# A change to a kernel

A Trainium2 kernel in raw Bass for eight cores. Each change is traced through the code before it is run; then its result is given, and at the end why.

## The inputs

From the reference program:

~~~python
kernel_name = 'mk_decoder_postln_d1_seqx_r8_95b9ea'
~~~

The reference program's inputs, by name, type and shape, before any split over the cores:

~~~text
x: float32 [16, 56, 256]
ctx_2048: float32 [16, 1500, 256]
mask_BxS2_ik0: int32 [16, 1500]
L0_attn_Wq: float32 [256, 256]
L0_attn_bq: float32 [256]
L0_attn_Wk: float32 [256, 128]
L0_attn_bk: float32 [128]
L0_attn_Wv: float32 [256, 128]
L0_attn_bv: float32 [128]
L0_attn_Wo: float32 [256, 256]
L0_attn_bo: float32 [256]
L0_attn_Wr: float32 [256, 16]
L0_attn_br: float32 [16]
L0_xattn_Wq: float32 [256, 256]
L0_xattn_bq: float32 [256]
L0_xattn_Wk: float32 [256, 256]
L0_xattn_bk: float32 [256]
L0_xattn_Wv: float32 [256, 256]
L0_xattn_bv: float32 [256]
L0_xattn_Wo: float32 [256, 256]
L0_xattn_bo: float32 [256]
L0_xattn_ln_gamma: float32 [256]
L0_xattn_ln_beta: float32 [256]
L0_xattn_residual_scale: float32 []
L0_ffn_weight_up: float32 [1024, 256]
L0_ffn_weight_down: float32 [256, 1024]
L0_ffn_norm_weight: float32 [256]
L0_ffn_gamma: float32 [256]
~~~

## The kernel

This version passes the check below. Parts that the changes do not touch are left out, as marked.

~~~python
from contextlib import ExitStack
import numpy as np
import concourse.bass as bass
from concourse import mybir
F32 = mybir.dt.float32
F32R = mybir.dt.float32r
BF16 = mybir.dt.bfloat16
I32 = mybir.dt.int32
ALU = mybir.AluOpType
ACT = mybir.ActivationFunctionType
AX = mybir.AxisListType
CORES = 8
BATCH, SEQ, D = 16, 56, 256
B = BATCH // CORES
CTX = 1500
NH, HD = 16, 16
NKV = 8
HID = 1024
SLOT = 64
KD = D // 128
HB = HID // 128
HG = 4
HN = HID // HG
CT = 125
NT = CTX // CT
NCH = 3
CH = CTX // NCH
TPC = NT // NCH
CHUNKS = B * NCH
PIECES = 2 + TPC
QUAD = 4 * SEQ
PAIR = 2 * SEQ
HQ = 2 * QUAD
RING = 4
PR = 5
CR = 3
CS = 4
WP = 4
FIRST = 4
TURN_AT, SCORE_AT, PROBS_AT = 8, 12, 19
EXP_AT = 14
LATE = 6
BETWEEN = 3
MAGNITUDE_TILES = (0, 0, 0, 1, 1, 2, 2, 3)
SUMS_AT = 4
TERNARY_TILES = (6, 7, 8, 10, 11, 12, 14, 16)
FINISH_TILES = (17, 19)
WARM_FIRST, WARM_OUT, WARM_NORM = 8, 3, 23
SCALE = float(HD) ** -0.5
CLIP = 50.0
EXP_MAX = float(np.exp(np.float64(CLIP)))
EXP_MIN = float(np.exp(np.float64(-CLIP)))
NEG = -1e30
MAGIC = 1.5 * 2.0 ** 23
QB = 127.0
R_BQK, R_BO1, R_EARLY = 0, 384, 640
R_BO2, R_LNG, R_LNB, R_NW, R_FG, R_LATE = 0, 256, 512, 768, 1024, 1280
K_ID, K_D8, K_D4, K_D2, K_DJ, K_DH, K_COS, K_SIN = 0, 128, 136, 140, 142, 144, 160, 176
C_BV1, C_BQ2, C_BK2, C_BV2, C_BR, C_RS = 192, 194, 196, 198, 200, 201
C_HALF = 202
K_ALL = 204
W_QK, W_V, W_R, W_FIRST = 0, 384, 512, 544
def spread(ap, axis, n):
    ap = ap.unsqueeze(axis)
    shape = list(ap.shape)
    shape[axis] = n
    return ap.to_broadcast(shape)
def build(nc, x, xT, ctx_in, mask, w_first, w_o, w_q2, w_k2, w_v2, w_o2, w_up, w_down,
          rows_early, rows_late, consts, out):
    with ExitStack() as ctx:
        def sb(name, shape, dt=F32):
            return ctx.enter_context(nc.sbuf_tensor(name, shape, dt))
        def sem(name):
            return ctx.enter_context(nc.semaphore(name))
        SC = ctx.enter_context(nc.psum_tensor("SC", [128, 2, 2, 512], F32))
        A = [ctx.enter_context(nc.psum_tensor(f"A{i}", [128, 512], F32)) for i in range(2)]
        W = [ctx.enter_context(nc.psum_tensor(f"W{i}", [128, 512], F32)) for i in range(2)]
        ring = [W[0], W[1], A[0], A[1]]
        S = [SC[:, i // 2, i % 2, :] for i in range(4)]
        kc = sb("kc", [128, K_ALL])
        ident = kc[:, K_ID:K_ID + 128]
        d8 = kc[:, K_D8:K_D8 + 8]
        d4 = kc[:, K_D4:K_D4 + 4]
        dj = kc[:, K_DJ:K_DJ + 2]
        dh = kc[0:SLOT, K_DH:K_DH + 16]
        rl = sb("rl", [128, R_LATE])
        sgam, lng_rs = (rl[:, r:r + D] for r in (R_FG, R_LNG))
        ones = sb("ones", [128, 128])
        warm_w = sb("warm_w", [128, 128], BF16)
        ones_b = sb("ones_b", [128, SLOT], BF16)
        half = sb("half", [128, 1])
        neg_half = sb("neg_half", [128, 1])
        neg_magic = sb("neg_magic", [128, 1])
        wo2 = sb("wo2", [128, KD, D])
        wk = [sb(f"wk_{s}", [128, KD, D], F32R) for s in ("hi", "lo")]
# ... lines 96 to 99 left out
        wdn = sb("wdn", [128, HB, D], F32R)
        wsum = sb("wsum", [128, 2, WP])
        wscale = sb("wscale", [128, 2])
        wpos = sb("wpos", [128, 2])
        wneg = sb("wneg", [128, 2])
        nbr = sb("nbr", [128, 1])
        rs = sb("rs", [128, 1])
        rs2 = sb("rs2", [128, 1])
        mski = sb("mski", [CT, B * NT], I32)
        mscale = sb("mscale", [CT, B * NT])
        mbias = sb("mbias", [CT, B * NT])
# ... lines 111 to 117 left out
        kst = [sb(f"kst{b}", [128, KD, CTX]) for b in range(B)]
        v2 = [sb(f"v2_{b}", [128, NT, NH // 2, 4, HD]) for b in range(B)]
        wk_raw, wv_raw = (sb(f"w{c}_raw", [128, KD * D])[:, :] for c in "kv")
        with ExitStack() as lent:
            def early(name, shape, dt=F32):
                return lent.enter_context(nc.sbuf_tensor(name, shape, dt))
# ... lines 124 to 143 left out
            m8 = early("m8", [SLOT, 8])
            negm = early("negm", [SLOT, SEQ], BF16)
            drop = early("drop", [SLOT, NH, SEQ], BF16)
            st_max = early("st_max", [128, NH])
            st_sum = early("st_sum", [128, NH])
            st_rec = early("st_rec", [128, NH])
            stats1 = early("stats1", [128, 6])
            mv1 = early("mv1", [128, 2])
            eps1 = early("eps1", [128, 1])
            rstd1 = early("rstd1", [128, 1])
        pe4 = pe[:, :].rearrange("p (g j k) -> p g j k", g=NKV, j=2)[:, :, :, 0:SEQ]
        pe3 = pe[:, :].rearrange("p (h k) -> p h k", k=SLOT)[:, :, 0:SEQ]
        qbd = [sb(f"qbd{b}", [128, KD, 4, SEQ]) for b in range(B)]
        P = [sb(f"P{i}", [CT, 2 * HQ]) for i in range(PR)]
        swapped = sb("swapped", [128, KD, SEQ])
        rec = sb("rec", [128, KD, SEQ])
        num = sb("num", [128, KD, SEQ])
        small = sb("small", [128, 36])
        stats2, mv2, stats3, mv3, stats4, mv4 = (
            small[:, o:o + n] for o, n in ((0, 6), (6, 2), (8, 6), (14, 2), (16, 6), (22, 2)))
        eps, eps3, rstd, rstd3, root, scale3 = (small[:, 24 + i:25 + i] for i in range(6))
        umax, least, unit, quant, s5 = (small[:, 30 + i:31 + i] for i in range(5))
        rows = craw[:, 0, :, :].rearrange("p k n -> p (k n)")
        dl, x2 = (rows[:, D * i:D * i + D] for i in range(2))
        rows_2 = craw[:, 1, :, :].rearrange("p k n -> p (k n)")
# ... lines 169 to 201 left out
        w_means = sem("w_means")
# ... lines 203 to 250 left out
        k_ready = sem("k_ready")
        v_ready = sem("v_ready")
        qbd_ready = sem("qbd_ready")
        s2_ready = sem("s2_ready")
        p2_exp = sem("p2_exp")
# ... lines 256 to 275 left out
        hTlo_ready = sem("hTlo_ready")
        dn_ready = sem("dn_ready")
        y3_steps = sem("y3_steps")
        y3_ready = sem("y3_ready")
        VALUES = range(2, PIECES)
        ORDER = [(n, r) for n in (0, 1) for r in VALUES] + [(0, 0)] + [(n, r) for n in (2, 3) for r in VALUES]
        ORDER += [(0, 1)] + [(n, r) for n in (1, 2, 3) for r in range(2)]
        BEFORE = len(ORDER)
        ORDER += [(4, r) for r in VALUES] + [(4, 0), (4, 1), (5, 2), (5, 3), (5, 4), (5, 5), (5, 0), (5, 1)]
        RINGS = [i % RING for i in range(BEFORE + LATE)]
        RINGS += [(3, 0, 1)[i % 3] for i in range(len(ORDER) - len(RINGS))]
        def column(p):
            r, h, i = p // 4, p // 2 % 2, p % 2
            return 4 * h + 2 * r + i
        def between(t):
            first = BEFORE + LATE + 2 * t
            return first, min(first + 2, len(ORDER))
        def bank_of(i):
            return ring[RINGS[i]]
        def last_piece(ring_bank, end):
            return max((j for j in range(end) if RINGS[j] == ring_bank), default=None)
        def k_count(i):
            return sum(r < 2 for _, r in ORDER[:i + 1])
        def v_count(i):
            return sum(r >= 2 for _, r in ORDER[:i + 1])
        def hT_group(part, g):
            n = HB // HG
            return hT[part][:, n * g:n * g + n, :].rearrange("p k n -> p (k n)")
        def steps_with(t, tiles):
            return [step for step, tile in enumerate(tiles) if tile == t]
        def ternary_part(i, part):
            n = KD * HID // WP
            return (up_raw, down_raw)[i], slice(n * part, n * part + n)
        def at(n, r):
            return ORDER.index((n, r))
        def chunk_end(n):
            return max(at(n, r) for r in range(PIECES)) + 1
        block = ctx.enter_context(nc.Block())
        @block.sync
        def _(sp):
            def chunk(n):
                if n >= CR:
                    sp.wait_ge(clo_ready, n - CR + 1)
                sp.dma_start(craw[:, n % CR, :, :], ctx_in[n, :, :, :]).then_inc(c_in[n % CR], 16)
# ... lines 320 to 324 left out
            sp.dma_start(w1[:, :, W_V:W_FIRST], w_first[:, :, W_V:W_FIRST]).then_inc(w1_rest_in, 16)
            sp.dma_start(kc[:, :], consts).then_inc(const_in, 16)
            sp.dma_start(re[:, :], rows_early.partition_broadcast(128)).then_inc(re_in, 16)
            sp.dma_start(wk_raw, w_k2).then_inc(wk_in, 16)
# ... lines 329 to 344 left out
        def _(te):
# ... lines 346 to 424 left out
            products = ((0, 0), (1, 0), (0, 1))
            def bank_free(ring_bank, end=len(ORDER)):
                before = last_piece(ring_bank, end)
                if before is not None:
                    if ORDER[before][1] < 2:
                        te.wait_ge(k_ready, k_count(before))
                    else:
                        te.wait_ge(v_ready, v_count(before))
            def product(i, s):
# ... lines 434 to 436 left out
                if s == 0:
                    te.wait_ge(chi_ready, n + 1)
                if n == 0 and r in (0, 2) and s < 2:
                    te.wait_ge((whi_ready, wlo_ready)[s], 2 - r // 2)
                if ci == 1:
                    te.wait_ge(clo_ready, n + 1)
                c = (chi, clo)[ci]
                for k in range(KD):
                    first, last = s == 0 and k == 0, s == 2 and k == KD - 1
                    if r < 2:
                        mm = te.matmul(bank[:, 0:CH], wk[wi][:, k, 128 * r:128 * r + 128],
                                       c[:, n % CS, k, :], start=first, stop=last)
                    else:
                        mm = te.matmul(bank[0:CT, 0:D], c[:, n % CS, k, CT * (r - 2):CT * (r - 1)],
                                       wv[wi][:, k, :], start=first, stop=last)
                if s == 2:
                    mm.then_inc(piece_ready, 1)
            def piece(i):
                bank_free(RINGS[i], i)
                for s in range(3):
                    product(i, s)
            def pieces(first, last):
                for i in range(first, last):
                    piece(i)
            def scores(t):
                b, i = divmod(t, NT)
                if i % TPC == 0:
                    te.wait_ge(k_ready, max(k_count(at(b * NCH + i // TPC, r)) for r in range(2)))
                if t >= 2:
                    te.wait_ge(p2_exp, t - 1)
                if i == 0:
                    te.wait_ge(qbd_ready, b + 1)
                for r in range(KD):
                    for h in range(2):
                        rows_h = slice(64 * h, 64 * h + 64)
                        mm = te.matmul(SC[0:CT, t % 2, h, QUAD * r:QUAD * r + QUAD],
                                       kst[b][rows_h, r, CT * i:CT * i + CT], qbd[b][rows_h, r, :, :],
                                       start=r == 0, stop=r == KD - 1)
                mm.then_inc(s2_ready, 1)
            def weigh(t):
                b, i = divmod(t, NT)
                te.wait_ge(p2_clip, t + 1)
                if i == 0:
                    te.wait_ge(set_den, b + 1)
                    bank_free(RING - B + b)
                if i % TPC == 0:
                    te.wait_ge(v_ready, max(v_count(at(b * NCH + i // TPC, r)) for r in range(2, PIECES)))
                for k in range(KD):
                    for e in range(2):
                        for g in range(4):
                            p = 4 * k + g
                            c = PAIR * column(p) + SEQ * e
                            mm = te.matmul(A[b][32 * g:32 * g + 32, SEQ * (2 * k + e):SEQ * (2 * k + e) + SEQ],
                                           v2[b][0:CT, i, p, 2 * e:2 * e + 2, :], P[t % PR][:, c:c + SEQ],
                                           start=i == 0 and k == e == 0, stop=i == NT - 1 and k == e == 1)
                mm.then_inc(pv_done, 1)
            def out_bias():
                te.wait_ge(rl_in, 16)
                te.wait_ge(wo2_in, 16)
                te.wait_ge(num_steps, 2)
                te.matmul(A[0][:, 0:D], ones[0:1, :], rl[0:1, R_BO2:R_BO2 + D], start=True, stop=False)
            def out_project():
                te.wait_ge(o2_ready, B)
                for k in range(KD):
                    mm = te.matmul(A[0][:, 0:D], o2T[:, k, :], wo2[:, k, :], start=False, stop=k == KD - 1)
                mm.then_inc(d3_ready, 1)
            def keep_warm(bank, n):
                for _ in range(n):
                    te.matmul(bank[:, 0:512], warm_w[:, :], spread(warm_w[:, :], 1, 4), start=True, stop=True)
            te.wait_ge(set_warm, 1)
            keep_warm(S[0], WARM_FIRST)
# ... lines 508 to 520 left out
            pieces(20, 21)
            stage1(6)
            pieces(21, 23)
            stage1(7)
            pieces(23, 24)
            stage1(8)
            pieces(24, between(0)[0])
            scores(0)
            scores(1)
            for t in range(B * NT):
                if t < BETWEEN:
                    pieces(*between(t))
                if t + 2 < B * NT:
                    scores(t + 2)
                weigh(t)
                if t == SUMS_AT:
                    bank_free(1)
                    te.wait_ge(w_abs, 2 * WP)
                    te.matmul(W[1][:, 0:2 * WP], ones[:, :], wsum[:, :, :].rearrange("p i w -> p (i w)"),
                              start=True, stop=True).then_inc(w_sums, 1)
            out_bias()
            keep_warm(SC[:, 1, 0, :], WARM_OUT)
            out_project()
            keep_warm(SC[:, 1, 0, :], WARM_NORM)
            te.wait_ge(w_ternary, 2 * WP)
            te.wait_ge(xq_ready, 1)
            for k in range(KD):
                te.transpose(W[k][:, 0:128], xn[:, 128 * k:128 * k + 128], ident).then_inc(xqT_ready, 1)
            for g in range(HG):
                for k in range(KD):
                    if g == 0:
# ... lines 552 to 554 left out
            def turn(g):
                te.wait_ge(h_ready, g + 1)
                for k in range(HN // 128):
                    mm = te.transpose(turned[g][:, 128 * k:128 * k + 128], th[:, HN * g + 128 * k:HN * g + 128 * k + 128],
                                      ident)
                mm.then_inc(hT_ready, 1)
            def down(g, part):
                te.wait_ge((hThi_ready, hTlo_ready)[part], g + 1)
                for k in range(HB // HG * g, HB // HG * (g + 1)):
                    mm = te.matmul(W[1][:, 0:D], hT[part][:, k, :], wdn[:, k, :],
                                   start=part == 0 and k == 0, stop=part == 1 and k == HB - 1)
                return mm
# ... lines 567 to 576 left out
        def _(se):
            def split_weights(i):
                hi, r, arrived = ((wv[0], wv_raw, wv_in), (wk[0], wk_raw, wk_in))[i]
                se.wait_ge(arrived, 16)
                se.copy(hi[:, :, :].rearrange("p k n -> p (k n)"), r).then_inc(whi_ready, 1)
            def take_piece(i):
                n, r = ORDER[i]
                b, c = divmod(n, NCH)
                bank = bank_of(i)
                se.wait_ge(piece_ready, i + 1)
                if r < 2:
                    se.activation(kst[b][:, r, CH * c:CH * c + CH], bank[:, 0:CH], ACT.Identity,
                                  bias=kc[:, C_BK2 + r:C_BK2 + r + 1]).then_inc(k_ready, 1)
                else:
                    se.copy(v2[b][0:CT, TPC * c + r - 2, :, 0:4:3, :],
                            bank[0:CT, 0:D].rearrange("p (g e d) -> p g e d", e=2, d=HD)).then_inc(v_ready, 1)
            def take_pieces(first, last):
                for i in range(first, last):
                    take_piece(i)
            def split_high(n):
                se.wait_ge(c_in[n % CR], 16 * (n // CR) + 16)
                if n >= CS:
                    se.wait_ge(piece_ready, chunk_end(n - CS))
                se.wait_ge(chi_ready, n)
                se.copy(chi[:, n % CS, :, :], craw[:, n % CR, :, :]).then_inc(chi_ready, 1)
            def magnitudes(i, part):
                r, arrived = ((up_raw, up_in), (down_raw, down_in))[i]
                o = (wup, wdn)[i][:, :, :].rearrange("p k n -> p (k n)")
                n = KD * HID // WP
                cols = slice(n * part, n * part + n)
                se.wait_ge(arrived, 16)
                se.activation(o[:, cols], r[:, cols], ACT.Abs, accum_out=wsum[:, i, part:part + 1]).then_inc(w_abs, 1)
            def exponentials(t):
                se.wait_ge(s2_ready, t + 1)
                if t >= PR:
                    se.wait_ge(pv_done, t - PR + 1)
                se.activation(P[t % PR][:, :].rearrange("p (a n) -> p a n", a=2), SC[0:CT, t % 2, :, 0:HQ], ACT.Exp,
                              bias=mbias[:, t:t + 1], scale=mscale[:, t:t + 1]).then_inc(p2_exp, 1)
            split_weights(0)
            split_high(1)
            take_pieces(0, FIRST)
            se.wait_ge(set_cols, 2)
            se.wait_ge(route_ready, 1)
            se.activation(er[:, :], S[1][0:SLOT, 0:SLOT], ACT.Exp, bias=nbr[0:SLOT, :], scale=-1.0).then_inc(er_ready, 1)
            split_weights(1)
            split_high(2)
            take_pieces(FIRST, TURN_AT)
            se.wait_ge(qT_ready, 1)
            se.copy(qT[:, :, :].rearrange("p j n -> p (j n)"), S[0][:, 0:256]).then_inc(qT_copied, 1)
            take_pieces(TURN_AT, 8)
            split_high(3)
            take_pieces(8, EXP_AT)
            se.wait_ge(s1_sub, 2)
            se.activation(pe3, pe3, ACT.Exp, scale=SCALE).then_inc(p1_exp, 1)
            take_pieces(EXP_AT, PROBS_AT)
            se.wait_ge(pT_ready, 1)
            se.copy(pT[:, 0:4, :].rearrange("p g n -> p (g n)"), S[0]).then_inc(pTa_copied, 1)
            take_pieces(19, 20)
            se.wait_ge(oT_ready, 1)
            for j in range(2):
                se.activation(oT[:, j, :], S[0][:, 128 * j:128 * j + 128], ACT.Identity,
                              bias=kc[:, C_BV1 + j:C_BV1 + j + 1]).then_inc(oT_copied, 1)
            take_pieces(20, 21)
            split_high(4)
            take_pieces(21, 22)
            se.wait_ge(x1T_ready, 1)
            se.copy(x1T[:, :, :].rearrange("p j n -> p (j n)"), S[2][:, 0:256]).then_inc(x1T_copied, 1)
            take_pieces(22, 24)
            se.wait_ge(q2_ready, 1)
            for r in range(KD):
                se.activation(q2[:, r, :], S[3][:, 128 * r:128 * r + 128], ACT.Identity,
                              bias=kc[:, C_BQ2 + r:C_BQ2 + r + 1]).then_inc(q2_copied, 1)
            take_pieces(24, 26)
            split_high(5)
            take_pieces(26, between(0)[0])
            se.wait_ge(set_mask, 2)
            for t in range(B * NT):
                exponentials(t)
                if 1 <= t <= BETWEEN:
                    take_pieces(*between(t - 1))
                for step in steps_with(t, MAGNITUDE_TILES):
                    magnitudes(*divmod(step, WP))
            se.wait_ge(xqT_ready, 1)
            se.activation(xqT[:, 0, :], W[0][:, 0:128], ACT.Identity, bias=neg_magic[:, :]).then_inc(xqT_copied[0], 1)
            se.wait_ge(s5_ready, 1)
            for g in range(HG):
                se.wait_ge(up_ready, g + 1)
                se.activation(th[:, HN * g:HN * g + HN], S[g][:, 0:HN], ACT.Tanh, scale=s5).then_inc(tanh_ready, 1)
            for g in range(HG):
                se.wait_ge(hT_ready, g + 1)
                se.copy(hT_group(0, g), turned[g][:, 0:HN]).then_inc(hThi_ready, 1)
            se.wait_ge(y3_ready, 1)
            se.dma_start(out[1, :, :], y3[SLOT:SLOT + SEQ, :]).then_inc(y_out, 16)
        @block.gpsimd
        def _(ge):
            ge.memset(ones[:, :], 1.0).then_inc(set_ones, 1)
            ge.memset(ones_b[:, :], 1.0).then_inc(set_ones, 1)
            ge.memset(neg_half[:, :], -0.5).then_inc(set_ones, 1)
# ... lines 675 to 678 left out
            def split_weights(i):
                hi, lo, r = ((wv[0], wv[1], wv_raw), (wk[0], wk[1], wk_raw))[i]
                ge.wait_ge(whi_ready, i + 1)
                ge.tensor_tensor(lo[:, :, :].rearrange("p k n -> p (k n)"), r,
                                 hi[:, :, :].rearrange("p k n -> p (k n)").bitcast(F32), ALU.subtract)\
                  .then_inc(wlo_ready, 1)
            def split_low(n):
                ge.wait_ge(chi_ready, n + 1)
                ge.wait_ge(clo_ready, n)
                if n >= CS:
                    ge.wait_ge(piece_ready, chunk_end(n - CS))
                ge.tensor_tensor(clo[:, n % CS, :, :], craw[:, n % CR, :, :], chi[:, n % CS, :, :].bitcast(F32),
                                 ALU.subtract).then_inc(clo_ready, 1)
# ... lines 692 to 699 left out
            ge.wait_ge(x_in, 16)
            ge.tensor_tensor(xb[:, :], xt[:, :], re[:, R_BO1:R_BO1 + D], ALU.add).then_inc(xb_ready, 1)
            ge.wait_ge(set_ones, 4)
            ge.wait_ge(y1_eps, 1)
# ... lines 704 to 711 left out
        def _(ve):
            heads = "p (h d) -> p h d"
            def split(n):
                ve.wait_ge(c_in[n], 16)
                ve.tensor_copy(chi[:, n, :, :], craw[:, n, :, :]).then_inc(chi_ready, 1)
                ve.wait_ge(chi_ready, n + 1)
                ve.tensor_tensor(clo[:, n, :, :], craw[:, n, :, :], chi[:, n, :, :].bitcast(F32), ALU.subtract)\
                  .then_inc(clo_ready, 1)
            sig = [0]
            def sig_step(ins):
                sig[0] += 1
                ins.then_inc(sig_steps, 1)
            def sig_wait():
                ve.wait_ge(sig_steps, sig[0])
            def route(part):
                if part == 0:
                    ve.wait_ge(er_ready, 1)
                    sig_step(ve.tensor_scalar(er[:, :], er[:, :], 1.0, None, ALU.add))
                    sig_wait()
                    sig_step(ve.reciprocal(sg[0][:, 0:SEQ], er[:, 0:SEQ]))
                elif part <= 4:
                    now, nxt = sg[0 if part == 1 else 1 + part % 2], sg[1 + (part - 1) % 2]
                    sig_wait()
                    sig_step(ve.max(m8[:, :], now[:, :]))
                    sig_wait()
                    sig_step(ve.match_replace(nxt[:, :], m8[:, :], now[:, :], -1.0))
                else:
                    sig_wait()
                    ve.tensor_scalar(negm[:, :], sg[2][:, 0:SEQ], 0.0, NEG, ALU.is_ge, ALU.mult).then_inc(negm_ready, 1)
            def ternary(step):
                i, part = divmod(step, WP)
                r, cols = ternary_part(i, part)
                o = (wup, wdn)[i][:, :, :].rearrange("p k n -> p (k n)")[:, cols]
                below = o if i == 0 else o.bitcast(F32)
                if step == 0:
                    ve.wait_ge(w_bounds, 2)
                ve.tensor_scalar(o, r[:, cols], wneg[:, i:i + 1], None, ALU.is_lt).then_inc(w_below, 1)
                ve.wait_ge(w_below, step + 1)
                ve.scalar_tensor_tensor(o, r[:, cols], wpos[:, i:i + 1], below, ALU.is_gt, ALU.subtract)\
                  .then_inc(w_ternary, 1)
            def queries(b):
                src = q2[:, :, SLOT * b:SLOT * b + SEQ]
                ve.wait_ge(q2_copied, KD)
                ve.tensor_tensor(qbd[b][:, :, :, :], spread(src, 2, 4), spread(spread(d4, 1, KD), 3, SEQ), ALU.mult)\
                  .then_inc(qbd_ready, 1)
            ve.memset(warm_w[:, :], 1.0).then_inc(set_warm, 1)
            ve.memset(pe[:, :], 0.0).then_inc(set_zero, 1)
            ve.memset(o2T[:, :, :], 0.0).then_inc(set_zero, 1)
            ve.memset(sg[0][:, SEQ:SEQ + 4], 2.0).then_inc(set_zero, 1)
            split(0)
            ve.wait_ge(const_in, 16)
            ve.tensor_scalar(nbr[:, :], kc[:, C_BR:C_BR + 1], -1.0, None, ALU.mult).then_inc(set_cols, 1)
            ve.tensor_scalar(rs[:, :], kc[:, C_RS:C_RS + 1], 0.0, 0.3, ALU.max, ALU.min).then_inc(set_cols, 1)
            ve.wait_ge(re_in, 16)
            ve.wait_ge(qk_ready, 1)
            ve.tensor_tensor(qk[:, :], S[2][:, 0:384], re[:, R_BQK:R_BQK + 384], ALU.add).then_inc(qk_biased, 1)
            q3, r3 = (a[:, :].rearrange(heads, d=HD) for a in (qk, qkr))
            ve.wait_ge(qk_biased, 1)
            for o, i in ((slice(0, 8), slice(8, 16)), (slice(8, 16), slice(0, 8))):
                ve.tensor_tensor(r3[:, :, o], q3[:, :, i], spread(kc[:, K_SIN + o.start:K_SIN + o.stop], 1, 24),
                                 ALU.mult).then_inc(rope_sin, 1)
            ve.tensor_tensor(rcos[:, :].rearrange(heads, d=HD), q3, spread(kc[:, K_COS:K_COS + HD], 1, 24), ALU.mult)\
              .then_inc(rope_cos, 1)
            ve.wait_ge(rope_cos, 1)
            ve.wait_ge(rope_sin, 2)
            ve.tensor_tensor(qkr[:, :], qkr[:, :], rcos[:, :], ALU.add).then_inc(roped, 1)
            route(0)
            ve.wait_ge(set_zero, 3)
# ... lines 780 to 787 left out
            for b in range(B):
                ve.tensor_tensor(vbd[:, b, :, :].rearrange("p g (j d) -> p g j d", j=2),
                                 spread(S[3][:, 128 + 128 * b:256 + 128 * b].rearrange("p (g d) -> p g d", d=HD), 2, 2),
                                 spread(spread(dj, 2, HD), 1, NKV), ALU.mult).then_inc(vbd_ready, 1)
            for j in range(2):
                ve.wait_ge(s1_ready, j + 1)
                s3 = S[j][:, 0:NKV * SEQ].rearrange("p (g k) -> p g k", g=NKV)
                ve.tensor_reduce(st_max[:, 8 * j:8 * j + 8], s3, AX.X, ALU.max).then_inc(s1_max, 1)
                ve.wait_ge(s1_max, j + 1)
                ve.tensor_tensor(pe4[:, :, j, :], s3, spread(st_max[:, 8 * j:8 * j + 8], 2, SEQ), ALU.subtract)\
                  .then_inc(s1_sub, 1)
            ve.wait_ge(mask_in, 16)
            ve.tensor_scalar(mbias[:, :], mski[:, :], 0.5, None, ALU.is_gt).then_inc(set_mask, 1)
            ve.wait_ge(set_mask, 1)
            ve.tensor_scalar(mscale[:, :], mbias[:, :], SCALE, None, ALU.mult).then_inc(mask_read, 1)
            ve.wait_ge(mask_read, 1)
            ve.tensor_scalar(mbias[:, :], mbias[:, :], CLIP, -CLIP, ALU.mult, ALU.add).then_inc(set_mask, 1)
            ve.wait_ge(rl_in, 16)
            ve.wait_ge(set_cols, 2)
            ve.tensor_scalar(lng_rs, lng_rs, rs[:, :], None, ALU.mult).then_inc(gain_ready, 1)
            ve.tensor_tensor(rs2[:, :], rs[:, :], rs[:, :], ALU.mult).then_inc(gain_ready, 1)
            ve.wait_ge(p1_exp, 1)
            ve.tensor_reduce(st_sum[:, :], pe3, AX.X, ALU.add).then_inc(p1_sum, 1)
            ve.wait_ge(p1_sum, 1)
            ve.reciprocal(st_rec[:, :], st_sum[:, :]).then_inc(p1_rec, 1)
            ve.wait_ge(p1_rec, 1)
            ve.tensor_tensor(pe3, pe3, spread(st_rec[:, :], 2, SEQ), ALU.mult).then_inc(p1_norm, 1)
            ve.wait_ge(pT_ready, 2)
            ve.tensor_copy(pT[:, 4:8, :].rearrange("p g n -> p (g n)"), S[1]).then_inc(pTb_copied, 1)
            ve.wait_ge(o1_ready, 1)
            ve.wait_ge(xb_ready, 1)
            ve.tensor_tensor(y1, S[1][:, 0:D], xb[:, :], ALU.add).then_inc(y1_ready, 1)
            ve.wait_ge(y1_ready, 1)
            ve.bn_stats(stats1[:, :], y1).then_inc(y1_stats, 1)
            ve.wait_ge(y1_stats, 1)
            ve.bn_aggr(mv1[:, :], stats1[:, :]).then_inc(y1_aggr, 1)
            ve.wait_ge(y1_aggr, 1)
            ve.tensor_scalar(eps1[:, :], mv1[:, 1:2], 1e-5, None, ALU.add).then_inc(y1_eps, 1)
            ve.wait_ge(y1_rstd, 1)
            ve.tensor_scalar(x1[:, :], y1, mv1[:, 0:1], rstd1[:, :], ALU.subtract, ALU.mult).then_inc(y1_normed, 1)
            queries(0)
            queries(1)
            ve.wait_ge(y1_normed, 1)
            ve.tensor_tensor(x1b[:, :], x1[:, :], rl[:, R_LNB:R_LNB + D], ALU.add).then_inc(x1b_ready, 1)
            def finish(b, part):
                blocks = A[b][:, 0:2 * PAIR].rearrange("p (k e q) -> p e k q", k=KD, e=2)
                low, high = (kc[:, C_HALF + e:C_HALF + e + 1] for e in range(2))
                if part == 0:
                    ve.wait_ge(pv_done, NT * (b + 1))
                    ve.tensor_scalar(swapped[:, :, :], blocks[:, 1], low, None, ALU.mult).then_inc(den_steps, 1)
                    ve.wait_ge(den_steps, 4 * b + 1)
                    ve.scalar_tensor_tensor(swapped[:, :, :], blocks[:, 0], high, swapped[:, :, :],
                                            ALU.mult, ALU.add).then_inc(den_steps, 1)
                    ve.wait_ge(den_steps, 4 * b + 2)
                    ve.stream_shuffle(rec[:, :, :], swapped[:, :, :], [(i + HD) % 32 for i in range(32)])\
                      .then_inc(den_steps, 1)
                    ve.tensor_scalar(num[:, :, :], blocks[:, 0], low, None, ALU.mult).then_inc(num_steps, 1)
                else:
                    ve.wait_ge(den_steps, 4 * b + 3)
                    ve.reciprocal(rec[:, :, :], rec[:, :, :]).then_inc(den_steps, 1)
                    ve.wait_ge(num_steps, 3 * b + 1)
                    ve.scalar_tensor_tensor(num[:, :, :], blocks[:, 1], high, num[:, :, :], ALU.mult, ALU.add)\
                      .then_inc(num_steps, 1)
                    ve.wait_ge(den_steps, 4 * b + 4)
                    ve.wait_ge(num_steps, 3 * b + 2)
                    ve.tensor_tensor(num[:, :, :], num[:, :, :], rec[:, :, :], ALU.mult).then_inc(num_steps, 1)
                    ve.wait_ge(num_steps, 3 * b + 3)
                    ve.tensor_tensor(o2T[:, :, SLOT * b:SLOT * b + SEQ], num[:, :, :],
                                     spread(kc[:, C_BV2:C_BV2 + KD], 2, SEQ), ALU.add).then_inc(o2_ready, 1)
            for t in range(B * NT):
                b, i = divmod(t, NT)
                ve.wait_ge(p2_exp, t + 1)
                ve.tensor_scalar(P[t % PR][:, :], P[t % PR][:, :], EXP_MAX, EXP_MIN, ALU.min, ALU.max).then_inc(p2_clip, 1)
                if t == SUMS_AT + 1:
                    ve.wait_ge(w_sums, 1)
                    ve.tensor_reduce(wscale[:, :], W[1][:, 0:2 * WP].rearrange("p (i w) -> p i w", w=WP), AX.X, ALU.add)\
                      .then_inc(w_means, 1)
                    ve.wait_ge(w_means, 1)
                    ve.tensor_scalar(wscale[:, :], wscale[:, :], 1.0 / (D * HID), 1e-8, ALU.mult, ALU.max)\
                      .then_inc(w_means, 1)
                    ve.wait_ge(w_means, 2)
                    ve.tensor_scalar(wpos[:, :], wscale[:, :], 0.5, None, ALU.mult).then_inc(w_bounds, 1)
                    ve.tensor_scalar(wneg[:, :], wscale[:, :], -0.5, None, ALU.mult).then_inc(w_bounds, 1)
                    ve.tensor_scalar(sgam, sgam, wscale[:, 1:2], None, ALU.mult)\
                      .then_inc(sgam_ready, 1)
                for step in steps_with(t, TERNARY_TILES):
                    ternary(step)
                for part in steps_with(t, FINISH_TILES):
                    finish(0, part)
            for part in range(2):
                finish(1, part)
            steps = [0]
            def step(ins):
                steps[0] += 1
                ins.then_inc(t_steps, 1)
            def wait_steps():
                ve.wait_ge(t_steps, steps[0])
# ... lines 885 to 890 left out
            wait_steps()
            ve.tensor_scalar(eps, mv2[:, 1:2], rs2[:, :], 1e-5, ALU.mult, ALU.add).then_inc(eps_ready, 1)
            step(ve.scalar_tensor_tensor(dl, A[0][:, 0:D], mv2[:, 0:1], lng_rs, ALU.subtract, ALU.mult))
            wait_steps()
# ... lines 895 to 901 left out
            mean, var = mv3[:, 0:1], mv3[:, 1:2]
            ve.tensor_scalar(eps, var, 1.0 + 1e-6, 1e-11, ALU.mult, ALU.add).then_inc(eps_ready, 1)
            step(ve.scalar_tensor_tensor(xn, x2, mean, rl[:, R_NW:R_NW + D], ALU.subtract, ALU.mult))
            ve.tensor_scalar(eps3, var, 1e-5, None, ALU.add).then_inc(eps_ready, 1)
            wait_steps()
            step(ve.tensor_reduce(umax, xn, AX.X, ALU.max, apply_absolute_value=True))
# ... lines 908 to 913 left out
            wait_steps()
            ve.tensor_scalar(xn, xn, quant, MAGIC, ALU.mult, ALU.add).then_inc(xq_ready, 1)
            ve.wait_ge(sgam_ready, 1)
            ve.wait_ge(w_bounds, 2)
            ve.wait_ge(pow_done, 3)
            ve.tensor_scalar(s5, unit, scale3, wpos[:, 0:1], ALU.mult, ALU.mult).then_inc(s5_ready, 1)
            ve.wait_ge(xqT_ready, 2)
            ve.tensor_scalar(xqT[:, 1, :], W[1][:, 0:128], -MAGIC, None, ALU.add).then_inc(xqT_copied[1], 1)
            ve.wait_ge(pow_done, 4)
            ve.tensor_scalar(x2, x2, mean, rstd3, ALU.subtract, ALU.mult).then_inc(x2_kept, 1)
            for g in range(HG):
                ve.wait_ge(tanh_ready, g + 1)
                units = th[:, HN * g:HN * g + HN]
                ve.scalar_tensor_tensor(units, units, 1.0, S[g][:, 0:HN], ALU.add, ALU.mult).then_inc(h_ready, 1)
            for g in range(HG):
                ve.wait_ge(hThi_ready, g + 1)
# ... lines 930 to 935 left out
            ve.wait_ge(y3_steps, 1)
            ve.scalar_tensor_tensor(y3, x2, 2.0, ffn, ALU.mult, ALU.add).then_inc(y3_steps, 1)
            ve.wait_ge(y3_steps, 2)
            ve.bn_stats(stats4, y3).then_inc(y3_steps, 1)
            ve.wait_ge(y3_steps, 3)
            ve.bn_aggr(mv4, stats4).then_inc(y3_steps, 1)
            ve.wait_ge(y3_steps, 4)
            ve.tensor_scalar(eps, mv4[:, 1:2], 1e-5, None, ALU.add).then_inc(eps_ready, 1)
            ve.wait_ge(pow_done, 5)
            ve.tensor_scalar(y3, y3, mv4[:, 0:1], rstd, ALU.subtract, ALU.mult).then_inc(y3_ready, 1)
def kernel(**inputs):
    import concourse.bacc as bacc
    from concourse.bass_utils import run_bass_kernel_spmd
    a = {k: np.asarray(v) for k, v in inputs.items()}
    def by_partition(w):
        return w.reshape(-1, 128, w.shape[1]).transpose(1, 0, 2)
    def flat(w):
        return by_partition(w).reshape(128, -1)
    order = np.concatenate([np.arange(HD) + HD * h for j in range(2) for h in range(j, NH, 2)])
    twice = np.concatenate([np.arange(HD) + HD * (h // 2) for h in range(NH)])
    w_r = np.zeros((D, 32), np.float32)
    w_r[:, :NH] = a["L0_attn_Wr"]
    p = np.arange(128)[:, None]
    consts = np.zeros((128, K_ALL), np.float32)
    consts[:, K_ID:K_ID + 128] = p == np.arange(128)
    consts[:, K_D8:K_D8 + 8] = p // HD == np.arange(8)
    consts[:, K_D4:K_D4 + 4] = (p // HD) % 4 == np.arange(4)
    consts[:, K_DJ:K_DJ + 2] = p // SLOT == np.arange(2)
    heads = np.concatenate([np.arange(j, NH, 2) for j in range(2)])
    consts[:, K_DH:K_DH + NH] = p % 32 == heads
    inv_freq = (1.0 / np.float32(1000000.0) ** (np.arange(0, HD, 2, dtype=np.float32) / HD)).astype(np.float32)
    freqs = (np.arange(SEQ, dtype=np.float32)[:, None] * inv_freq).astype(np.float32)
    for b in range(B):
        r = slice(SLOT * b, SLOT * b + SEQ)
        consts[r, K_COS:K_COS + HD] = np.tile(np.cos(freqs), 2)
        consts[r, K_SIN:K_SIN + HD] = np.concatenate([-np.sin(freqs), np.sin(freqs)], 1)
    consts[:, C_BV1:C_BV1 + 2] = a["L0_attn_bv"][twice].reshape(2, 128).T
    consts[:, C_BQ2:C_BQ2 + 2] = a["L0_xattn_bq"].reshape(2, 128).T
    consts[:, C_BK2:C_BK2 + 2] = a["L0_xattn_bk"].reshape(2, 128).T
    consts[:, C_BV2:C_BV2 + 2] = a["L0_xattn_bv"].reshape(2, 128).T
    for b in range(B):
        consts[32 * b:32 * b + NH, C_BR] = a["L0_attn_br"]
    consts[:, C_RS] = a["L0_xattn_residual_scale"]
    consts[:, C_HALF:C_HALF + 2] = p // HD % 2 == np.arange(2)
    shared = {
        "w_first": by_partition(np.concatenate(
            [a["L0_attn_Wq"][:, order], a["L0_attn_Wk"], a["L0_attn_Wv"], w_r], 1)),
        "w_o": by_partition(a["L0_attn_Wo"]),
# ... lines 984 to 1004 left out
    for core in range(CORES):
# ... lines 1006 to 1009 left out
    args = [nc.dram_tensor(f"in_{k}", feeds[0][f"in_{k}"].shape, mybir.dt.from_np(feeds[0][f"in_{k}"].dtype),
                           kind="ExternalInput").ap() for k in names]
    out = nc.dram_tensor("out", (B, SEQ, D), F32, kind="ExternalOutput").ap()
# ... lines 1013 to 1016 left out
~~~

## The check

Each version is built for the chip and then run in the instruction-level simulator with its race detector on. The run must end, and the outputs must be finite and agree with the reference within bounds. A version can fail by a data race, a semaphore race, a deadlock, NaN or inf, wrong values, a read of memory that it has not written, or a refusal by the build. The simulator fills memory that was never written with NaN and refuses most reads of bytes that still belong to an earlier tile.

## Change 1, to the kernel above

~~~diff
--- before.py
+++ after.py
@@ -41,9 +41,10 @@
 EXP_AT = 14
 LATE = 6
 BETWEEN = 3
-MAGNITUDE_TILES = (0, 0, 0, 1, 1, 2, 2, 3)
+TWO_SLOTS = 4
+MAGNITUDE_TILES = (None, None, None, None, 0, 1, 2, 3)
 SUMS_AT = 4
-TERNARY_TILES = (6, 7, 8, 10, 11, 12, 14, 16)
+TERNARY_TILES = (6, 7, 8, 9, 10, 11, 12, 13)
 FINISH_TILES = (17, 19)
 WARM_FIRST, WARM_OUT, WARM_NORM = 8, 3, 23
 SCALE = float(HD) ** -0.5
@@ -55,7 +56,7 @@
 QB = 127.0
 R_BQK, R_BO1, R_EARLY = 0, 384, 640
 R_BO2, R_LNG, R_LNB, R_NW, R_FG, R_LATE = 0, 256, 512, 768, 1024, 1280
-K_ID, K_D8, K_D4, K_D2, K_DJ, K_DH, K_COS, K_SIN = 0, 128, 136, 140, 142, 144, 160, 176
+K_ID, K_D8, K_DJ, K_DH, K_COS, K_SIN = 0, 128, 142, 144, 160, 176
 C_BV1, C_BQ2, C_BK2, C_BV2, C_BR, C_RS = 192, 194, 196, 198, 200, 201
 C_HALF = 202
 K_ALL = 204
@@ -72,15 +73,15 @@
             return ctx.enter_context(nc.sbuf_tensor(name, shape, dt))
         def sem(name):
             return ctx.enter_context(nc.semaphore(name))
-        SC = ctx.enter_context(nc.psum_tensor("SC", [128, 2, 2, 512], F32))
+        SC = ctx.enter_context(nc.psum_tensor("SC", [128, 3, 2, 512], F32))
         A = [ctx.enter_context(nc.psum_tensor(f"A{i}", [128, 512], F32)) for i in range(2)]
-        W = [ctx.enter_context(nc.psum_tensor(f"W{i}", [128, 512], F32)) for i in range(2)]
+        W = [SC[:, 2, i, :] for i in range(2)]
         ring = [W[0], W[1], A[0], A[1]]
         S = [SC[:, i // 2, i % 2, :] for i in range(4)]
         kc = sb("kc", [128, K_ALL])
         ident = kc[:, K_ID:K_ID + 128]
         d8 = kc[:, K_D8:K_D8 + 8]
-        d4 = kc[:, K_D4:K_D4 + 4]
+        d2 = kc[:, C_HALF:C_HALF + 2]
         dj = kc[:, K_DJ:K_DJ + 2]
         dh = kc[0:SLOT, K_DH:K_DH + 16]
         rl = sb("rl", [128, R_LATE])
@@ -153,7 +154,7 @@
             rstd1 = early("rstd1", [128, 1])
         pe4 = pe[:, :].rearrange("p (g j k) -> p g j k", g=NKV, j=2)[:, :, :, 0:SEQ]
         pe3 = pe[:, :].rearrange("p (h k) -> p h k", k=SLOT)[:, :, 0:SEQ]
-        qbd = [sb(f"qbd{b}", [128, KD, 4, SEQ]) for b in range(B)]
+        qbd = [sb(f"qbd{b}", [128, KD, 2, SEQ]) for b in range(B)]
         P = [sb(f"P{i}", [CT, 2 * HQ]) for i in range(PR)]
         swapped = sb("swapped", [128, KD, SEQ])
         rec = sb("rec", [128, KD, SEQ])
@@ -285,8 +286,14 @@
         RINGS = [i % RING for i in range(BEFORE + LATE)]
         RINGS += [(3, 0, 1)[i % 3] for i in range(len(ORDER) - len(RINGS))]
         def column(p):
-            r, h, i = p // 4, p // 2 % 2, p % 2
-            return 4 * h + 2 * r + i
+            r, rg = divmod(p, 4)
+            return 4 * (rg % 2) + 2 * (rg // 2) + r
+        def slot_of(t):
+            return t % 2 if t < TWO_SLOTS else (t - TWO_SLOTS + 2) % 3
+        def use_before(t):
+            return max((j for j in range(t) if slot_of(j) == slot_of(t)), default=None)
+        def ahead(t):
+            return min(t + (2 if t < TWO_SLOTS - 2 else 3), B * NT)
         def between(t):
             first = BEFORE + LATE + 2 * t
             return first, min(first + 2, len(ORDER))
@@ -458,27 +465,38 @@
             def pieces(first, last):
                 for i in range(first, last):
                     piece(i)
-            def scores(t):
-                b, i = divmod(t, NT)
-                if i % TPC == 0:
-                    te.wait_ge(k_ready, max(k_count(at(b * NCH + i // TPC, r)) for r in range(2)))
-                if t >= 2:
-                    te.wait_ge(p2_exp, t - 1)
-                if i == 0:
-                    te.wait_ge(qbd_ready, b + 1)
+            def scores(u):
+                if u < B * NT:
+                    b, i = divmod(u, NT)
+                    if i % TPC == 0:
+                        te.wait_ge(k_ready, max(k_count(at(b * NCH + i // TPC, r)) for r in range(2)))
+                    if i == 0:
+                        te.wait_ge(qbd_ready, b + 1)
+                    if use_before(u) is not None:
+                        te.wait_ge(p2_exp, use_before(u) + 1)
+                    if u == TWO_SLOTS:
+                        bank_free(0)
+                        bank_free(1)
                 for r in range(KD):
-                    for h in range(2):
-                        rows_h = slice(64 * h, 64 * h + 64)
-                        mm = te.matmul(SC[0:CT, t % 2, h, QUAD * r:QUAD * r + QUAD],
-                                       kst[b][rows_h, r, CT * i:CT * i + CT], qbd[b][rows_h, r, :, :],
-                                       start=r == 0, stop=r == KD - 1)
-                mm.then_inc(s2_ready, 1)
+                    for rg in range(4):
+                        t = u - rg // 2
+                        if 0 <= t < B * NT:
+                            b, i = divmod(t, NT)
+                            rows_g = slice(32 * rg, 32 * rg + 32)
+                            c = QUAD * (rg // 2) + PAIR * r
+                            mm = te.matmul(SC[0:CT, slot_of(t), rg % 2, c:c + PAIR],
+                                           kst[b][rows_g, r, CT * i:CT * i + CT], qbd[b][rows_g, r, :, :],
+                                           start=rg < 2 and r == 0, stop=rg >= 2 and r == KD - 1)
+                if u > 0:
+                    mm.then_inc(s2_ready, 1)
             def weigh(t):
                 b, i = divmod(t, NT)
                 te.wait_ge(p2_clip, t + 1)
                 if i == 0:
                     te.wait_ge(set_den, b + 1)
                     bank_free(RING - B + b)
+                    if b == 1:
+                        te.wait_ge(w_means, 1)
                 if i % TPC == 0:
                     te.wait_ge(v_ready, max(v_count(at(b * NCH + i // TPC, r)) for r in range(2, PIECES)))
                 for k in range(KD):
@@ -530,13 +548,13 @@
             for t in range(B * NT):
                 if t < BETWEEN:
                     pieces(*between(t))
-                if t + 2 < B * NT:
-                    scores(t + 2)
+                for u in range(ahead(t - 1) + 1 if t else 2, ahead(t) + 1):
+                    scores(u)
                 weigh(t)
                 if t == SUMS_AT:
-                    bank_free(1)
+                    bank_free(3)
                     te.wait_ge(w_abs, 2 * WP)
-                    te.matmul(W[1][:, 0:2 * WP], ones[:, :], wsum[:, :, :].rearrange("p i w -> p (i w)"),
+                    te.matmul(A[1][:, 0:2 * WP], ones[:, :], wsum[:, :, :].rearrange("p i w -> p (i w)"),
                               start=True, stop=True).then_inc(w_sums, 1)
             out_bias()
             keep_warm(SC[:, 1, 0, :], WARM_OUT)
@@ -610,7 +628,7 @@
                 se.wait_ge(s2_ready, t + 1)
                 if t >= PR:
                     se.wait_ge(pv_done, t - PR + 1)
-                se.activation(P[t % PR][:, :].rearrange("p (a n) -> p a n", a=2), SC[0:CT, t % 2, :, 0:HQ], ACT.Exp,
+                se.activation(P[t % PR][:, :].rearrange("p (a n) -> p a n", a=2), SC[0:CT, slot_of(t), :, 0:HQ], ACT.Exp,
                               bias=mbias[:, t:t + 1], scale=mscale[:, t:t + 1]).then_inc(p2_exp, 1)
             split_weights(0)
             split_high(1)
@@ -648,6 +666,8 @@
                               bias=kc[:, C_BQ2 + r:C_BQ2 + r + 1]).then_inc(q2_copied, 1)
             take_pieces(24, 26)
             split_high(5)
+            for part in range(WP):
+                magnitudes(0, part)
             take_pieces(26, between(0)[0])
             se.wait_ge(set_mask, 2)
             for t in range(B * NT):
@@ -752,7 +772,7 @@
             def queries(b):
                 src = q2[:, :, SLOT * b:SLOT * b + SEQ]
                 ve.wait_ge(q2_copied, KD)
-                ve.tensor_tensor(qbd[b][:, :, :, :], spread(src, 2, 4), spread(spread(d4, 1, KD), 3, SEQ), ALU.mult)\
+                ve.tensor_tensor(qbd[b][:, :, :, :], spread(src, 2, 2), spread(spread(d2, 1, KD), 3, SEQ), ALU.mult)\
                   .then_inc(qbd_ready, 1)
             ve.memset(warm_w[:, :], 1.0).then_inc(set_warm, 1)
             ve.memset(pe[:, :], 0.0).then_inc(set_zero, 1)
@@ -860,7 +880,7 @@
                 ve.tensor_scalar(P[t % PR][:, :], P[t % PR][:, :], EXP_MAX, EXP_MIN, ALU.min, ALU.max).then_inc(p2_clip, 1)
                 if t == SUMS_AT + 1:
                     ve.wait_ge(w_sums, 1)
-                    ve.tensor_reduce(wscale[:, :], W[1][:, 0:2 * WP].rearrange("p (i w) -> p i w", w=WP), AX.X, ALU.add)\
+                    ve.tensor_reduce(wscale[:, :], A[1][:, 0:2 * WP].rearrange("p (i w) -> p i w", w=WP), AX.X, ALU.add)\
                       .then_inc(w_means, 1)
                     ve.wait_ge(w_means, 1)
                     ve.tensor_scalar(wscale[:, :], wscale[:, :], 1.0 / (D * HID), 1e-8, ALU.mult, ALU.max)\
@@ -959,7 +979,6 @@
     consts = np.zeros((128, K_ALL), np.float32)
     consts[:, K_ID:K_ID + 128] = p == np.arange(128)
     consts[:, K_D8:K_D8 + 8] = p // HD == np.arange(8)
-    consts[:, K_D4:K_D4 + 4] = (p // HD) % 4 == np.arange(4)
     consts[:, K_DJ:K_DJ + 2] = p // SLOT == np.arange(2)
     heads = np.concatenate([np.arange(j, NH, 2) for j in range(2)])
     consts[:, K_DH:K_DH + NH] = p % 32 == heads
~~~

### Trace

1. The diff, in its order.
   - Constants: `TWO_SLOTS = 4`; `MAGNITUDE_TILES` loses its first four steps; `TERNARY_TILES` is packed tighter.
   - `K_D4` and `K_D2` go, and `d2` reads `kc` columns 202:204.
   - `SC` grows to three slots of two banks, and `W` becomes its third slot.
   - `qbd` halves to `[128, KD, 2, SEQ]`.
   - `column` is rewritten; `slot_of`, `use_before` and `ahead` are new.
   - `scores(u)` now issues row groups of 32 for two tiles, with waits on `p2_exp`, `k_ready`, `qbd_ready` and two `bank_free` calls.
   - `weigh` gains a wait on `w_means`.
   - The TensorE loop runs `scores` further ahead; the sums move from `W[1]` to `A[1]`.
   - ScalarE reads `slot_of(t)` and does four `magnitudes` before the tile loop.
   - VectorE: `queries` uses `d2`; the reduce reads `A[1]`.
   - Host: the `K_D4` columns are no longer filled.

2. PSUM space. `SC` takes 3·2 = 6 banks and `A` takes 2, so 8 in all, the whole 16 KiB per partition. `W[i]` is a `[128, 512]` view of one bank, sliced as `S` already is. It fits.

3. Is the query operand right? `d2` is `p // HD % 2 == e`, filled through `C_HALF` (202, 203), inside `K_ALL = 204`. The product has shape [128, 2, 2, 56]. A 32-row group holds two heads of 16, so mask e keeps head 2p+e of pair p = 4r + rg. The matmul takes 112 moving columns from it, which is `PAIR`. The names agree. Whether a left-out line still uses `d4` is not shown.

4. Do the columns agree between writer and reader? The score lands in half `rg % 2` at `QUAD * (rg // 2) + PAIR * r`. After the exponential copies `0:HQ` = 448 columns of each half, the offset in pairs is 4·(rg%2) + 2·(rg//2) + r, exactly `column(4r + rg)`. For p = 7 (r 1, rg 3) both give 7. The values land where `weigh` reads them.

5. Does accumulation state spoil a bank? Row group 0 or 1 with r = 0 starts and clears the bits of its bank. Then r = 1 writes columns 112:224, and the next call writes 224:336 and 336:448, all without start. The Trainium skill page on PSUM says a matmul without `first_mm` overwrites where the bit is clear, so each value is written once and is plain. The four row groups of one r go to four different banks: two halves of `slot_of(u)` and two of `slot_of(u-1)`.

6. Could different row groups meet in one bank? Tile u's h = 0 bank is last written by row group 0 with r = 1, then by row group 2 in call u+1. For u = 0 the sequence is rg0, rg1 (r = 1), then rg0, rg1, rg2 of call 1. Between the two writers, row group 0 takes another matmul, which needs the first to have streamed through that same row group. The last call, u = 24, has only rg2 and rg3; there rg2 follows its own earlier matmul, issued after rg0's. An overlap looks unlikely, though no semaphore separates them.

7. Slots. `slot_of` gives 0,1,0,1,2,0,1,2,... `use_before` gives 2→0, 3→1, 4→None, 5→2, 6→3, 7→4. The wait `p2_exp >= use_before + 1` protects each reuse. Tile 4 is the first in slot 2, which holds `W[0]` and `W[1]`, so it waits `bank_free(0)` and `bank_free(1)`. The bytes are guarded; the question is whether those waits can be met.

8. Piece numbers. `PIECES` = 6 and `VALUES` = 2..5. `ORDER` has 8+1+8+1+6 = 24 entries, so `BEFORE` = 24; then 12 more, 36 in all. `RINGS` for 30..35 are 3, 0, 1, 3, 0, 1. `between(0)` = 30..32, `between(1)` = 32..34, `between(2)` = 34..36. `last_piece(0, 36)` = 34, which is (5, 0), and `last_piece(1, 36)` = 35, which is (5, 1). Hence `bank_free(0)` waits `k_ready >= 11` and `bank_free(1)` waits `k_ready >= 12`.

9. TensorE order. `scores(0)` and `scores(1)` run before the loop. `ahead(0)` = 2, `ahead(1)` = 3, `ahead(2)` = 5.
   - t = 0: pieces 30, 31; `scores(2)`; `weigh(0)`.
   - t = 1: pieces 32, 33; `scores(3)`; `weigh(1)`.
   - t = 2: pieces 34, 35; `scores(4)`, `scores(5)`; `weigh(2)`.

   `if u > 0: mm.then_inc(s2_ready, 1)` makes `s2_ready` 1, 2, 3 after calls 1, 2, 3. The fourth increment is at the end of `scores(4)`, behind its two `bank_free` waits.

10. ScalarE order. At t = 1 it does `exponentials(1)` and takes 30, 31. At t = 2 it does `exponentials(2)`, which needs `s2_ready >= 3`, and takes 32, 33. At t = 3 it does `exponentials(3)`, whose first line is `se.wait_ge(s2_ready, t + 1)`, so 4; only after it comes `take_pieces(*between(t - 1))` with pieces 34 and 35.

11. Can `k_ready` reach 12 by another way? All pieces of types 0 and 1 number 6·2 = 12, and each increments once in `take_piece`. After piece 33 the count is 10. So `scores(4)` is held at `k_ready >= 11` until ScalarE takes piece 34. ScalarE is held at `s2_ready >= 4` until `scores(4)` finishes. Each waits on the other.

12. Does the earlier schedule explain why this was harmless before? There `scores(3)` finished tile 3 in its own call at t = 1, so ScalarE passed `exponentials(3)` and took the last pieces freely. Completion of a tile now comes one call later, and the slot-2 wait sits in exactly that call. The cycle is new.

13. The other places. `MAGNITUDE_TILES` with None leaves steps 4..7 at tiles 0..3, and steps 0..3 run before the loop, so `w_abs` still totals 8. The sums in `A[1]` wait `bank_free(3)`, piece 33, and `weigh` for b = 1 waits `w_means >= 1`, after the reduce read that bank. The ternary steps, at tiles 6..13, follow the bounds made at tile 5. None adds a fault.

14. Weighing. The row-group closeness of step 6 is at most a possibility. The cycle of steps 9 to 11 is fixed by program order on two engines and holds on every schedule: TensorE stops in `scores(4)`, ScalarE in `exponentials(3)`, and VectorE then waits for `p2_exp >= 4`. The forecast is a deadlock.

Verdict before the run: it deadlocks (chance of passing: 3 in 100).

### Result

The version failed with a data race.

~~~text
PsumBankConflict: PSUM bank conflict (core 0): PE WRITE(SC) and the earlier PE WRITE(SC) both use PSUM bank 0, partitions 0-31, and nothing orders them: the earlier instruction is PE instruction #248 and engine PE is only synchronized with PE instructions through #221. PSUM collision: two Tensor Engine matmuls from different row tiles (stationary operands at SBUF partitions 0 and 64, tiling mode 32x128) write the same PSUM bank quadrant (partitions 0-124 and 0-124) without ordering. The PE array runs different row tiles of one tiling mode concurrently; on trn2 this is NRT error 1004 (PSUM_COLLISION) at 4 or more fp32 columns per matmul and silently wrong sums at 1-2 columns.
Prior Instruction I-440 :  PE Matmult out=[dt.float32@SC_set+112:[[3072, 125], [1, 112]]] in=[dt.float32@qbd0_set+112:[[224, 32], [1, 112]], dt.float32@kst0_set+1500:[[3000, 32], [1, 125]]] start_tensor_calc=False stop_tensor_calc=False tile_size=(32, 128) tile_position=(0, 0) 
Current Instruction I-444 :  PE Matmult out=[dt.float32@SC_set+224:[[3072, 125], [1, 112]]] in=[dt.float32@qbd0_set+14336:[[224, 32], [1, 112]], dt.float32@kst0_set+192000:[[3000, 32], [1, 125]]] start_tensor_calc=False stop_tensor_calc=False tile_size=(32, 128) tile_position=(64, 0) 
~~~

## Trying a fix

The message names SC bank 0. PE #248, I-440, is `scores(0)` with rg 0, r 1: stationary rows 0-31, columns 112:224. I-444 is `scores(1)` with rg 2, r 0: rows 64-95, columns 224:336, same bank. PE had synchronized only through #221. The loop `t = u - rg // 2` splits one bank between row tiles of successive calls, with no semaphore between; step 6 judged that overlap unlikely. A repair that keeps these banks must complete a tile's rg 0 and 1 matmuls before its rg 2 and 3 ones; the same holds for bank 1. A wait at each call's head leaves one call's four row groups, on four banks, concurrent. The deadlock of steps 9 to 11 stands behind this, so ScalarE must take pieces 34 and 35 before `exponentials(3)`.

~~~diff
--- before.py
+++ after.py
@@ -254,4 +254,5 @@
         qbd_ready = sem("qbd_ready")
         s2_ready = sem("s2_ready")
+        s2_half = sem("s2_half")
         p2_exp = sem("p2_exp")
         p2_clip = sem("p2_clip")
@@ -478,4 +479,6 @@
                         bank_free(0)
                         bank_free(1)
+                if u > 0:
+                    te.wait_ge(s2_half, u)
                 for r in range(KD):
                     for rg in range(4):
@@ -488,4 +491,6 @@
                                            kst[b][rows_g, r, CT * i:CT * i + CT], qbd[b][rows_g, r, :, :],
                                            start=rg < 2 and r == 0, stop=rg >= 2 and r == KD - 1)
+                            if rg == 1 and r == KD - 1:
+                                mm.then_inc(s2_half, 1)
                 if u > 0:
                     mm.then_inc(s2_ready, 1)
@@ -672,7 +677,7 @@
             se.wait_ge(set_mask, 2)
             for t in range(B * NT):
-                exponentials(t)
                 if 1 <= t <= BETWEEN:
                     take_pieces(*between(t - 1))
+                exponentials(t)
                 for step in steps_with(t, MAGNITUDE_TILES):
                     magnitudes(*divmod(step, WP))
~~~

Calls 0 to 23 each raise `s2_half` once, on their last first-half matmul; call u waits for u, met by call u-1, and call 24 waits for 24. Slot reuse is already ordered through `p2_exp`. Pieces 34 and 35 need only `weigh(1)` and earlier takes, so `scores(4)` gets its `k_ready` counts and then frees `exponentials(3)`. The remaining risk is the earlier `magnitudes`, whose load conditions are left out, and one more semaphore. Chance of passing: 83 in 100.

The patched version passed the check.

The run confirms that `s2_half` orders the two halves, and so cures the fault; the patched version was not run on a chip. The wait also holds rg 0 and 1 of a call, though only rg 2 and 3 need it. `exponentials(1)` to `exponentials(3)` now wait for pieces. The run ended, but no run tested the reordering alone. The forecast's doubt about `magnitudes` rested on left-out load conditions.

## Why change 1 failed

The rule is in the message and in the Trainium skill's PSUM page: different row tiles of one tiling mode may run at once, and software must order their writes to the same quadrant of one bank. Disjoint columns do not help. Before the change, `h` chose both the rows and the bank, so within a slot each bank was written by one 64-row tile, and reuse of a slot went through `p2_exp`.

On a chip this pair is unclear. I-440 and I-444 have three matmuls between them, one again on row group 0, which may keep them apart in time. Nothing guarantees it, and an overlap would give error 1004 or wrong sums.

The trace in hindsight. Step 6 reached the pair and let it go: "An overlap looks unlikely, though no semaphore separates them." It leaned on another matmul on row group 0 to order a write from row group 2. The check asks for an ordering, and the code prints none between call 0 and call 1. Said of every call, "no semaphore" is too wide, in step 6 and in the text before the patch: calls 2 and 3 wait through `p2_exp` for `exponentials(0)` and `exponentials(1)`, which waited for the end of calls 1 and 2. Step 14 then called this "at most a possibility", although the order is missing on every schedule, and already in `scores(1)`, before the tile loop.

The deadlock of steps 9 to 11 recounts correctly, but no run showed it, since the conflict is met earlier. The patched version lacks that cycle: ScalarE takes pieces 34 and 35 straight after `exponentials(2)` and its `magnitudes`, and `exponentials(2)` needs calls 0 to 3, not `scores(4)`.

To carry over. When matmuls of different row tiles of one tiling mode write the same quadrant of one PSUM bank, even at disjoint columns, find an explicit drain or a chain of semaphore waits, direct or through another engine, from the last write of one row tile to the first write of the other; issue order and intervening matmuls are neither.
